# A change to a kernel

A Trainium2 kernel in raw Bass. Each change is traced through the code before it is run; then its result is given, and at the end why.

## The inputs

From the reference program:

~~~python
kernel_name = 'mk_vit_tower_d4_tok_img1024_r4_225faa'
~~~

The reference program's inputs, by name, type and shape:

~~~text
x: float32 [32, 3, 96, 96]
L0_tok_weight: float32 [256, 768]
L0_tok_class_token: float32 [1, 1, 256]
L0_tok_pos_embedding: float32 [1, 1, 256]
L0_attn_Wq: float32 [256, 256]
L0_attn_Wk: float32 [256, 256]
L0_attn_Wv: float32 [256, 256]
L0_attn_u: float32 [16, 16]
L0_attn_v: float32 [16, 16]
L0_attn_Wo: float32 [256, 256]
L0_attn_bo: float32 [256]
L0_ffn_w1: float32 [1024, 256]
L0_ffn_conv_w: float32 [1024, 1, 3]
L0_ffn_conv_b: float32 [1024]
L0_ffn_w2: float32 [256, 1024]
L1_attn_W1: float32 [256, 256]
L1_attn_b1: float32 [256]
L1_attn_W2: float32 [16, 256]
L1_attn_b2: float32 [16]
L1_attn_W3: float32 [16, 256]
L1_attn_b3: float32 [16]
L1_attn_A: float32 [256, 16]
L1_ffn_W1: float32 [4, 256, 1024]
L1_ffn_b1: float32 [4, 1024]
L1_ffn_W2: float32 [4, 1024, 256]
L1_ffn_b2: float32 [4, 256]
L1_ffn_Wu: float32 [256, 1]
L1_ffn_bu: float32 [1]
L2_attn_W_in: float32 [256, 1024]
L2_attn_conv_w: float32 [4, 1, 512]
L2_attn_conv_b: float32 [512]
L2_attn_W_x: float32 [512, 96]
L2_attn_W_dt: float32 [64, 512]
L2_attn_b_dt: float32 [512]
L2_attn_A_log: float32 [512, 16]
L2_attn_D: float32 [512]
L2_attn_W_out: float32 [512, 256]
L2_ffn_router_w: float32 [256, 16]
L2_ffn_gate_w: float32 [16, 256, 256]
L2_ffn_up_w: float32 [16, 256, 256]
L2_ffn_down_w: float32 [16, 256, 256]
L3_attn_w_ln1: float32 [256]
L3_attn_w_ln2: float32 [256]
L3_attn_W_qkvz: float32 [256, 3072]
L3_attn_W_ba: float32 [256, 16]
L3_attn_conv_w: float32 [2048, 4]
L3_attn_dt_bias: float32 [8]
L3_attn_A_log: float32 [8]
L3_attn_gate_norm_w: float32 [128]
L3_attn_W_out: float32 [1024, 256]
L3_attn_W_router: float32 [256, 8]
L3_attn_W_gate_e: float32 [8, 256, 128]
L3_attn_W_up_e: float32 [8, 256, 128]
L3_attn_W_down_e: float32 [8, 128, 256]
L3_ffn_w_ln1: float32 [256]
L3_ffn_Wq: float32 [256, 1024]
L3_ffn_Wkva: float32 [256, 64]
L3_ffn_Wkvb: float32 [32, 512]
L3_ffn_Wo: float32 [1024, 256]
L3_ffn_w_ln2: float32 [256]
L3_ffn_Wgate: float32 [256, 8]
L3_ffn_expert_bias: float32 [8]
L3_ffn_Wg: float32 [8, 256, 128]
L3_ffn_Wu: float32 [8, 256, 128]
L3_ffn_Wd: float32 [8, 128, 256]
L3_ffn_sWg: float32 [1, 256, 128]
L3_ffn_sWu: float32 [1, 256, 128]
L3_ffn_sWd: float32 [1, 128, 256]
~~~

## The kernel

This version passes the check below. Parts that the changes do not touch are left out, as marked.

~~~python
import math
from contextlib import ExitStack
import concourse.bass as bass
import numpy as np
from concourse import mybir
ALU = mybir.AluOpType
ACT = mybir.ActivationFunctionType
F32 = mybir.dt.float32
F32R = mybir.dt.float32r
BF16 = mybir.dt.bfloat16
U32 = mybir.dt.uint32
X = mybir.AxisListType.X
P = 128
B, S, D = 32, 37, 256
G = 3
TT = G * S
NT = 11
T = NT * TT
# ... lines 19 to 21 left out
BANK = 512
ROWS = [(0, 96), (96, TT)]
# ... lines 24 to 39 left out
    def sb(name, shape, dt=F32):
        return stack.enter_context(nc.sbuf_tensor(name, shape, dt))
# ... lines 42 to 44 left out
def chain(eng, sem, at=0):
    n = [0]
    def link(ins):
        n[0] += 1
        ins.then_inc(sem, 1)
        eng.wait_ge(sem, at + n[0] + 1)
    link.count = lambda: n[0]
# ... lines 52 to 59 left out
def norm_transpose(nc, name, h, xT, ident, eps, center, w_dram=None, w_plus=0.0, x_tok=None, turn=True,
                   loads=(), ahead=(), arms=()):
    with ExitStack() as stack:
        sb, ps = bufs(nc, stack)
        s = sems(nc, stack, " ".join(f"{name}_{x}" for x in (
# ... lines 65 to 75 left out
        pt = ps(f"{name}_pt", [P, KC * NCH, BANK])
# ... lines 77 to 81 left out
        def _(sp):
# ... lines 83 to 88 left out
            if loads:
                sp.wait_ge(s["loaded"], 16 * len(loads) + 1)
# ... lines 91 to 175 left out
def stage_tok(nc, d, h, ident):
    DIN = 768
    NK = DIN // P
    with ExitStack() as stack:
        sb, ps = bufs(nc, stack)
# ... lines 181 to 207 left out
        pt = [ps(f"tok_pt{u}", [P, 1024], BF16) for u in range(2)]
# ... lines 209 to 289 left out
        def _(dve):
# ... lines 291 to 294 left out
            def weights():
                dve.wait_ge(s["tok_wtot"], 1)
                link(nc.vector.tensor_scalar(wmean[:, :], pw[:, 0:1], 1.0 / (D * DIN), 1e-5, ALU.mult, ALU.max))
                link(nc.vector.reciprocal(wscale[:, :], wmean[:, :]))
                wf = w[:, :, :]
                link(nc.vector.tensor_scalar(wf, wf, wscale[:, 0:1], None, ALU.mult))
                link(nc.vector.tensor_scalar(wf, wf, ROUND, -ROUND, ALU.add, ALU.add))
                nc.vector.tensor_scalar(wq[:, :, :], wf, 1.0, -1.0, ALU.min, ALU.max).then_inc(s["tok_wq_ready"], 1)
# ... lines 303 to 357 left out
def stage_attn0(nc, d, h, xT, ident):
# ... lines 359 to 364 left out
    with ExitStack() as stack:
        sb, ps = bufs(nc, stack)
# ... lines 367 to 576 left out
        with ExitStack() as inner:
            sb2, ps2 = bufs(nc, inner)
            U = 2 * NT
# ... lines 580 to 656 left out
            def _(act):
# ... lines 658 to 666 left out
                def weights(u):
                    act.wait_ge(s["turned"], u + 1)
                    if u >= 2:
                        act.wait_ge(s["mix"], u - 1)
                    nc.scalar.activation(pT[:, u % 2, :, :].rearrange("p j t -> p (j t)"), psT[0:PR, u % 2, 0:4 * TT],
                                         ACT.Copy).then_inc(s["pT"], 1)
# ... lines 673 to 744 left out
def stage_ffn0(nc, d, h, xT, ident):
    F = 1024
# ... lines 747 to 755 left out
        sb, ps = bufs(nc, stack)
# ... lines 757 to 1008 left out
                nc.vector.tensor_scalar(one, one, ROUND, -ROUND, ALU.add, ALU.add).then_inc(s["whole"], 1)
# ... lines 1010 to 1090 left out
GROUPS = [(0, 4), (4, 8), (8, NT)]
# ... lines 1092 to 1095 left out
def gate1(nc, d, h, xT, ident, ahead):
    N = 16
    W = D + 2 * N
    with ExitStack() as stack:
        sb, ps = bufs(nc, stack)
# ... lines 1101 to 1108 left out
        (w, bias, _), loads = linear(sb, "gp", d["g_w"], W, d["g_bias"])
        pt = ps("g_pt", [P, KC * NCH, BANK])
# ... lines 1111 to 1120 left out
        def _(sp):
            for dst, src in loads:
                sp.dma_start(dst, src).then_inc(s["w_in"], 16)
# ... lines 1124 to 1133 left out
        def _(pe):
            norm_turn(nc, pe, s, x, ident, lambda g, k: pt[:, KC * g + k, :])
            pe.wait_ge(s["w_in"], 32)
# ... lines 1137 to 1205 left out
def norm_dve(nc, dve, s, link, h, xn, small, eps, center, w=None, w_plus=0.0, scale=1.0):
# ... lines 1207 to 1257 left out
def norm_turn(nc, pe, s, xn, ident, at, filled=6):
# ... lines 1259 to 1278 left out
def normed_experts(nc, name, h, acc, xT, ident, eps, center, w_norm, w_plus, w_dram, E, U, FC, gated, layer, extra,
                   loads, up_bias=None, w0=None, w0_in=None):
    I = FC * P
# ... lines 1282 to 1289 left out
    RB = min(2, (U + 1) // 2)
# ... lines 1291 to 1295 left out
    with ExitStack() as stack:
        sb, ps = bufs(nc, stack)
# ... lines 1298 to 1322 left out
        if gated:
            m8 = sb(f"{name}_m8b", [TT, NT, 8])
            idx = sb(f"{name}_idxb", [TT, NT, 8], U32)
            pick = sb(f"{name}_pick", [TT, NT, 2])
# ... lines 1327 to 1351 left out
        def slot(t, u, g):
# ... lines 1353 to 1355 left out
        def _(sp):
# ... lines 1357 to 1365 left out
            def fetch(i, u):
                r, q = raw(i, u)
                sp.wait_ge(s[f"split{r}"], q + 1)
                sp.dma_start(w[r][:, :], w_dram[span(i * U + u, 1)].rearrange("a p w -> p (a w)")
                             ).then_inc(s[f"w{r}"], 16)
# ... lines 1371 to 1377 left out
        def _(pool):
# ... lines 1379 to 1392 left out
            if acc is not h:
                for t in range(NT):
                    nc.gpsimd.tensor_tensor(acc[:, t, :], acc[:, t, :], h[:, t, :], ALU.add).then_inc(n["base"], 1)
# ... lines 1396 to 1398 left out
        def _(pe):
            norm_turn(nc, pe, n, xn, ident, turned)
            pe.wait_ge(n["armed"], 1)
            def router():
                pe.wait_ge(n["loaded"], 16 * len(loads))
# ... lines 1404 to 1482 left out
        def _(act):
            norm_act(nc, act, n, h, xn, small, center)
            act.wait_ge(n["armed"], 1)
            def weights(i, u):
                r, q = raw(i, u)
                act.wait_ge(s[f"w{r}"], (q + (r > 0)) * 16 + 1)
                if L:
                    act.wait_ge(s[f"used{u}"], i + 1)
                nc.scalar.activation(wh[u][:, :], w[r][:, :], ACT.Copy).then_inc(s[f"wh{r}"], 1)
# ... lines 1492 to 1557 left out
        def _(dve):
# ... lines 1559 to 1590 left out
            def scores():
                dve.wait_ge(n["logit_mm"], 1)
                nc.vector.tensor_tensor(logits[:, :, :],
                                        po[0:TT, 0, 0:NT * RN].rearrange("p (t e) -> p t e", e=RN),
                                        rbias[:, :].unsqueeze(1).broadcast_to(wide), ALU.add).then_inc(n["logit"], 1)
# ... lines 1596 to 1696 left out
            if acc is not h:
                dve.wait_ge(n["base"], NT)
# ... lines 1699 to 1704 left out
def turned_experts(nc, d, h, xT, ident, w0, w0_in):
    E, FC = 4, 8
    I = FC * P
# ... lines 1708 to 1715 left out
    with ExitStack() as stack:
        sb, ps = bufs(nc, stack)
# ... lines 1718 to 1732 left out
        rank = sb("e_rank", [P, 2, E, S])
# ... lines 1734 to 1739 left out
        def back(t):
            b, half = divmod(t, 2)
            return (pu[:, b, :] if b < 2 else acc[:, b - 2, :])[:, half * D:(half + 1) * D]
# ... lines 1743 to 1749 left out
        def _(sp):
            sp.dma_start(wu[:, :, :], d["e_wu"]).then_inc(n["c_in"], 16)
            sp.dma_start(b1[:, :], d["e_b1"]).then_inc(n["c_in"], 16)
            sp.dma_start(rank[:, :, :, :], d["e_rank"]).then_inc(n["c_in"], 16)
            for e in range(1, E):
                sp.wait_ge(n["wl"], 4 * e)
                sp.dma_start(w0[:, :], d["e_w"][e]).then_inc(n["w_in"], 16)
# ... lines 1757 to 1766 left out
        def _(pe):
# ... lines 1768 to 1826 left out
            for t in range(NT):
# ... lines 1828 to 1836 left out
                if t % 2 or t == NT - 1:
                    last.then_inc(n["back"], 1)
        @block.scalar
        def _(act):
# ... lines 1841 to 1870 left out
            for m in range(M):
# ... lines 1872 to 1875 left out
                if m % FC == FC - 1:
                    high(m)
                    if g == 1 and e + 1 < E:
                        act.wait_ge(n["w_in"], 16 * (e + 1))
# ... lines 1880 to 1885 left out
        def _(dve):
# ... lines 1887 to 1955 left out
            for t in range(0, NT, 2):
                dve.wait_ge(n["back"], t // 2 + 1)
                for i in range(t, min(t + 2, NT)):
                    rows = min(TT, TV - i * TT)
                    nc.vector.tensor_tensor(h[0:rows, i, :], h[0:rows, i, :], back(i)[0:rows, :], ALU.add
# ... lines 1961 to 1963 left out
        sb, ps = bufs(nc, stack)
# ... lines 1965 to 1968 left out
def layout_l1(i, o):
    o["g_w"] = cols(np.concatenate([i[f"L1_attn_W{n}"].T for n in (1, 2, 3)], 1), KC)
    o["g_bias"] = rep(np.concatenate([i[f"L1_attn_b{n}"] for n in (1, 2, 3)]))
    o["e_wu"] = np.repeat(cols(i["L1_ffn_Wu"], KC), P, 2)
    rank = (np.arange(4)[:, None] - np.arange(S)[None, :]) % 4
    o["e_rank"] = np.broadcast_to(np.stack([rank, 1.0 / (rank + 1.0)]).astype(np.float32), (P, 2, 4, S))
    o["e_w"] = np.concatenate([up_cols(i["L1_ffn_W1"]), up_cols(i["L1_ffn_W2"])], 2)
    o["e_b1"] = np.concatenate([i["L1_ffn_b1"].reshape(4 * 8, P).T,
                                i["L1_ffn_b2"].reshape(4, KC, P).transpose(2, 1, 0).reshape(P, KC * 4),
                                rep(i["L1_ffn_bu"], P)], 1)
def up_cols(w):
    e, k, n = w.shape
    return w.reshape(e, k // P, P, n).transpose(0, 2, 1, 3).reshape(e, P, -1)
def stage_scan(nc, d, h, xT, ident):
    DI, R, N, K = 512, 64, 16, 4
# ... lines 1984 to 1986 left out
    with ExitStack() as stack:
        sb, ps = bufs(nc, stack)
        sg = fresh(nc, stack, " ".join(f"s_{x}" for x in (
            NORM_SEMS + " w_in a_in in edge a_exp px_mm wide tap0 taps xc res_mm res_done dbl_mm dbl dt_mm pre "
            "pre_act abs e one ef ln bc_out w_out " + " ".join(f"bc{m}" for m in range(N))).split()))
# ... lines 1992 to 2001 left out
        bc_dram = nc.dram_tensor("s_bc", (NCH, N, 2, CH), F32, kind="Internal").ap()
# ... lines 2003 to 2006 left out
        with ExitStack() as inner:
            sb2, ps2 = bufs(nc, inner)
            w_in = sb2("s_w_in", [P, KC, 2 * DI])
# ... lines 2010 to 2014 left out
            xdbl = sb2("s_xdbl", [R + 2 * N, T])
# ... lines 2016 to 2020 left out
            acc = [one[:, :, :].rearrange("p t x -> p (t x)")[:, k * T:(k + 1) * T].rearrange("p (b j) -> p b j", j=S)
# ... lines 2022 to 2030 left out
            def _(sp):
                sp.dma_start(a[:, :, :], d["s_a"]).then_inc(sg["a_in"], 16)
                sp.dma_start(w_in[:, :, :], d["s_w_in"]).then_inc(sg["w_in"], 16)
# ... lines 2034 to 2046 left out
            def _(pe):
                norm_turn(nc, pe, sg, xn, ident, lambda g, k: pp[:, KC * g + k, :])
                pe.wait_ge(sg["w_in"], 16)
                def project(j, t, bank):
                    for k in range(KC):
                        last = nc.tensor.matmul(pp[:, bank, 0:CH], w_in[:, k, j * P:(j + 1) * P],
# ... lines 2053 to 2228 left out
        with ExitStack() as inner:
# ... lines 2230 to 2245 left out
            ycol = sb2("c_ycol", [P, C, T])
# ... lines 2247 to 2251 left out
            def slot(t, n):
# ... lines 2253 to 2268 left out
            def _(act):
                act.wait_ge(s["c_zero"], 2)
                for k, (u, n) in enumerate(at):
# ... lines 2272 to 2279 left out
                    nc.scalar.activation(da[k % 2][:, 0:HW].rearrange("p (b j) -> p b j", j=S)[:, :, 0:1],
                                         zero[:, :].unsqueeze(2), ACT.Copy).then_inc(s["c_da"], 1)
# ... lines 2282 to 2308 left out
            def _(pe):
                def project(t, n):
# ... lines 2311 to 2313 left out
                    for c in range(C):
                        last = nc.tensor.matmul(slot(t, n), ycol[:, c, n * TT:(n + 1) * TT], w_out[:, c, :],
# ... lines 2316 to 2339 left out
            def _(dve):
                def add(n):
                    t = max(x for x in range(NCH) if done[x] <= n)
                    dve.wait_ge(s["c_out_mm"], min(n + 2 - (n - done[t]) % 2, done[t + 1]) + 1)
                    nc.vector.tensor_tensor(h[:, n, :], h[:, n, :], slot(t, n), ALU.add).then_inc(s["c_out"], 1)
# ... lines 2345 to 2380 left out
def layout_scan(i, o):
# ... lines 2382 to 2384 left out
    o["s_cw"] = i["L2_attn_conv_w"].reshape(4, 4, P).transpose(2, 1, 0)
    o["s_cb"] = i["L2_attn_conv_b"].reshape(4, P).T
    o["s_b_dt"] = i["L2_attn_b_dt"].reshape(4, P).T
    o["s_a"] = i["L2_attn_A_log"].reshape(4, P, 16).transpose(1, 2, 0)
    o["s_d"] = i["L2_attn_D"].reshape(4, P).T
    o["s_w_out"] = cols(i["L2_attn_W_out"], 4)
def router(sb, name, w_dram, bias_dram, iota_dram, E):
    layer, loads = linear(sb, name, w_dram, E, bias_dram)
# ... lines 2393 to 2399 stand in the diff
    return made
def capacity_experts(nc, d, x, xT, layer, tables, w, w_in, w_dram, h, ident):
    E, F, J = 16, 2, 3
    I = F * P
    UPW = 2 * KC * I
    WC = UPW + F * D
# ... lines 2406 to 2420 stand in the diff
        m8 = sb("mt_m8b", [TT, NT, 8])
        idx = sb("mt_idxb", [TT, NT, 8], U32)
        pick = sb("mt_pick", [TT, NT, 2])
        hot = sb("mt_hotb", [TT, NT, 2, E])
        ids = sb("mt_idsb", [TT, NT, 2, E])
        hotT = sb("mt_hotT", [2 * E, T])
        cum = sb("mt_cumb", [2 * E, T])
        one = sb("mt_one", [2 * E, T])
        rank = sb("mt_rankb", [TT, NT, 2])
        match = sb("mt_matchb", [TT, 2 * NT, CAP])
# ... lines 2431 to 2438 stand in the diff
        xh = [sb(f"me_xh{b}", [P, KC, CW], F32R) for b in range(2)]
        xl = [sb(f"me_xl{b}", [P, KC, CW], F32R) for b in range(2)]
        sg = [sb(f"me_sg{b}", [P, CW]) for b in range(4)]
        hh = [sb(f"me_hh{b}", [P, F, CW], F32R) for b in range(2)]
        hl = [sb(f"me_hl{b}", [P, F, CW], F32R) for b in range(2)]
        y = [sb(f"me_yb{b}", [P, J, D]) for b in range(2)]
        spent = match[:, :, :].rearrange("p n c -> p (n c)")[:, 0:NT * D].rearrange("p (t n) -> p t n", n=D)
        yg = [x[:, :, :], spent]
        pt = ps("me_pt", [P, KC, BANK])
        pu = [ps(f"me_pu{f}", [P, 2, BANK]) for f in range(F)]
        po = ps("me_po", [P, 2 * BANK])
        turned = [pu[0][:, 0, :], pu[0][:, 1, :], pu[1][:, 0, :]]
# ... lines 2451 to 2475 stand in the diff
                if e >= 3:
                    act.wait_ge(s["me_down_mm"], e - 3 + 2)
                act.wait_ge(w_in[e % RB], (e // RB + 1) * 16 + 1)
                nc.scalar.activation(wh[e % 3][:, :], w[e % RB][:, :], ACT.Copy).then_inc(s["me_hi"], 1)
            def high_x(e):
# ... lines 2481 to 2483 left out
                nc.scalar.activation(xh[e % 2][:, :, :], pt[:, :, 0:CW], ACT.Copy).then_inc(s["me_xh"], 1)
# ... lines 2485 to 2500 left out
            for e in range(-1, E - 1):
                if e + 2 < E:
                    if e < 0:
                        high_x(0)
                    high_x(e + 2)
                for f in range(F):
                    hidden(e + 1, f)
# ... lines 2508 to 2513 stand in the diff
            for b in range(2):
                nc.gpsimd.memset(y[b][:, :, :], 0.0).then_inc(s["me_zero"], 1)
            def fetch(e):
                if e >= XB:
                    pool.wait_ge(s["me_xt_mm"], e - XB + 2)
                for j in range(J):
                    nc.gpsimd.indirect_dma_start(
# ... lines 2521 to 2539 stand in the diff
                for k in range(KC):
                    last = nc.tensor.matmul(po[0:TT, t * E:(t + 1) * E], xT[:, k, t * TT:(t + 1) * TT], w_r[:, k, :],
                                            start=(k == 0), stop=(k == KC - 1))
            last.then_inc(s["mt_logit_mm"], 1)
# ... lines 2544 to 2550 left out
            for t in range(NT):
                last = nc.tensor.matmul(po[0:TT, 2 * t:2 * t + 2], cum[:, t * TT:(t + 1) * TT], sel[:, :],
# ... lines 2553 to 2555 left out
            for k in range(2):
                for t in range(NT):
                    pe.wait_ge(s["mt_match"], k * NT + t + 2)
                    last = nc.tensor.matmul(pt[0:E, 0, k * CAP:(k + 1) * CAP], ids[:, t, k, :],
                                            match[:, k * NT + t, :], start=(t == 0), stop=(t == NT - 1))
            last.then_inc(s["mt_table_mm"], 1)
            pe.wait_ge(s["mt_table"], 2)
            for j in range(J):
                last = nc.tensor.transpose(pt[0:PASS, 1, j * E:(j + 1) * E], table[:, j:CW:J], ident[0:E, 0:E])
            last.then_inc(s["mt_table_turned"], 1)
            def turn(e):
                pe.wait_ge(g[f"me_x{e % XB}"], (e // XB + 1) * J * 16)
# ... lines 2568 to 2574 stand in the diff
                                                   ident[0:PASS, 0:PASS])
                last.then_inc(s["me_xt_mm"], 1)
            def up(e, f):
                n = F * e + f
# ... lines 2579 to 2592 left out
            def down(e):
                pe.wait_ge(s["me_low"], F * (e + 1) + 1)
                if e:
                    pe.wait_ge(s["me_y"], e + 1)
                for j in range(J):
                    o = po[0:PASS, j * D:(j + 1) * D]
# ... lines 2599 to 2619 left out
        def _(dve):
# ... lines 2621 to 2625 left out
            link(nc.vector.tensor_tensor(logits[:, :, :], po[0:TT, 0:NT * E].rearrange("p (t n) -> p t n", n=E),
                                         bias_r[:, :].unsqueeze(1).broadcast_to(wide), ALU.add))
            link(nc.vector.tensor_reduce(mx[:, :], logits[:, :, :], X, ALU.max))
            nc.vector.tensor_tensor(p[:, :, :], logits[:, :, :], mx[:, :].unsqueeze(2).broadcast_to(wide),
# ... lines 2630 to 2633 left out
            link(nc.vector.tensor_tensor(p[:, :, :], p[:, :, :], mx[:, :].unsqueeze(2).broadcast_to(wide), ALU.mult))
# ... lines 2635 to 2640 left out
            last.then_inc(s["mt_idx"], 1)
            dve.wait_ge(s["mt_idx"], 2)
            link(nc.vector.tensor_copy(pick[:, :, :], idx[:, :, 0:2]))
            for k in range(2):
                last = nc.vector.tensor_tensor(hot[:, :, k, :], pick[:, :, k:k + 1].broadcast_to(wide),
                                               iota[:, :].unsqueeze(1).broadcast_to(wide), ALU.is_equal)
            last.then_inc(s["mt_hot"], 1)
            dve.wait_ge(s["mt_hot"], 2)
            nc.vector.tensor_tensor(ids[:, :, :, :].rearrange("p t k e -> p t (k e)"),
# ... lines 2650 to 2657 stand in the diff
            link(last)
            link(nc.vector.tensor_tensor_scan(cum[:, :], one[:, :], hotT[:, :], 0.0, ALU.mult, ALU.add))
            nc.vector.tensor_tensor(cum[:, :], cum[:, :], hotT[:, :], ALU.mult).then_inc(s["mt_rank"], 1)
            dve.wait_ge(s["mt_rank_mm"], 2)
            link(nc.vector.tensor_copy(rank[:, :, :].rearrange("p t k -> p (t k)"), po[0:TT, 0:2 * NT]))
            for k in range(2):
                for t in range(NT):
                    nc.vector.tensor_scalar(match[:, k * NT + t, :], ranks[:, :], rank[:, t, k:k + 1], None,
                                            ALU.is_equal).then_inc(s["mt_match"], 1)
# ... lines 2667 to 2680 stand in the diff
                                        ).then_inc(s["me_split"], 1)
            def low_x(e):
                dve.wait_ge(s["me_xh"], e + 2)
                nc.vector.tensor_tensor(xl[e % 2][:, :, :], pt[:, :, 0:CW], xh[e % 2][:, :, :].bitcast(F32),
# ... lines 2685 to 2691 left out
                n = F * e + f
                dve.wait_ge(s["me_high"], n + 2)
                nc.vector.tensor_tensor(hl[e % 2][:, f, :], sg[n % 4][:, :], hh[e % 2][:, f, :].bitcast(F32),
                                        ALU.subtract).then_inc(s["me_low"], 1)
# ... lines 2696 to 2702 stand in the diff
                low_weights(e)
            for e in range(-1, E):
                if e + 2 < E:
                    if e < 0:
# ... lines 2707 to 2712 left out
                    evict(e)
                if e + 1 < E:
                    product(e + 1, 1)
                    low(e + 1, 1)
# ... lines 2717 to 2723 stand in the diff
            for t in range(NT):
                if t + 1 < NT:
                    first(t + 1)
                dve.wait_ge(s["me_half"], t + 2)
                nc.vector.scalar_tensor_tensor(h[:, t, :], yg[1][:, t, :], w2[:, t, 1:2], h[:, t, :], ALU.mult, ALU.add
                                               ).then_inc(s["me_sum"], 1)
def stage_moe2(nc, d, h, xT, ident):
    E, RB = 16, 8
    with ExitStack() as stack:
# ... lines 2733 to 2743 stand in the diff
        w_in = [s[f"m_w_in{b}"] for b in range(RB)]
# ... lines 2745 to 2760 stand in the diff
        "do_sq do_ms do_r do_g do_core do_c_mm do_c do_out_mm do_h do_v do_pow do_clear do_rq")
def stage_delta(nc, d, x, h, xT, ident):
    HK, HV, DK, K = 4, 8, 128, 4
    CV = 2 * HK + HV
    NQ = 2 * HK
    SP = S + K - 1
    PAD = T // NCH // S * SP
    W2 = HK * TT
    with ExitStack() as stack:
        sb, ps = bufs(nc, stack)
        mix = sb("d_mix", [P, CV, T])
# ... lines 2772 to 2779 left out
        late = armed(nc, stack, LATE + " ".join([""] + [f"da_out{r}" for r in range(AM)]
                                                + [f"do_z_io{r}" for r in range(ZR)] + [f"do_t{i}" for i in range(NT)]))
        a_dram = nc.dram_tensor("d_a", (B + 1, HV, S, S), F32, kind="Internal").ap()
        t_dram = nc.dram_tensor("d_t", (B + 1, HV, S, S), F32, kind="Internal").ap()
        b_dram = nc.dram_tensor("d_b", (2, B + 1, HV, S), F32, kind="Internal").ap()
        z_dram = nc.dram_tensor("d_z", (NT, TT, HV * DK), F32, kind="Internal").ap()
        with ExitStack() as inner:
            sb2, ps2 = bufs(nc, inner)
            s = fresh(nc, inner, " ".join(f"dn_{k}" for k in NORM_SEMS.split()) + " dc_loaded dc_one_var dc_one_rstd "
# ... lines 2789 to 2793 left out
            (w_ba, b_ba, _), loads = linear(sb2, "dp", d["d_w_ba"], 2 * HV, d["d_b_ba"])
# ... lines 2795 to 2807 left out
            squared = sb2("dc_sqb", [P, SQ, T])
# ... lines 2809 to 2820 left out
            sequences = xT[:, :, 0:T].rearrange("p k (b j) -> p k b j", j=S)
# ... lines 2822 to 2824 left out
            def _(sp):
                sp.dma_start(wn[:, :], d["d_ln1"]).then_inc(nm["w_loaded"], 16)
                for dst, src in loads:
# ... lines 2828 to 2836 left out
            def _(pe):
# ... lines 2838 to 2866 left out
                pe.wait_ge(s["dc_loaded"], 16 * len(loads))
# ... lines 2868 to 2942 left out
            def _(pool):
# ... lines 2944 to 2948 left out
                for c in range(CV):
# ... lines 2950 to 2959 left out
                    if 0 <= k < HK:
                        pool.wait_ge(s["dc_ss"], 1)
                        one = ss[:, :, k:k + 1]
                        nc.gpsimd.tensor_tensor(one, one, half[:, 0:1].unsqueeze(1).broadcast_to([TT, NT, 1]), ALU.pow).then_inc(s["dc_r"], 1)
                arm(nc, late)
            @block.vector
            def _(dve):
# ... lines 2967 to 2975 left out
                def decay():
# ... lines 2977 to 2982 left out
                    link(nc.vector.tensor_tensor(g[:, :, :], ln[:, :, :],
                                                 al[:, :].unsqueeze(1).broadcast_to([TT, NT, HV]), ALU.mult))
# ... lines 2985 to 3009 left out
                nc.vector.tensor_tensor(ba[:, :, :], pb[0:TT, 0:NT * 2 * HV].rearrange("p (t n) -> p t n", n=2 * HV),
                                        b_ba[:, :].unsqueeze(1).broadcast_to([TT, NT, 2 * HV]), ALU.add
                                        ).then_inc(s["dc_ba"], 1)
                for c in range(CV):
# ... lines 3014 to 3020 left out
                    if c == CV - 2:
# ... lines 3022 to 3024 left out
                        link(nc.vector.tensor_tensor(two, bk[:, :, 1, :].rearrange("p t (c r) -> p t c r", r=2),
                                                     ss[:, :, 0:HK].unsqueeze(3).broadcast_to([TT, NT, HK, 2]), ALU.mult))
# ... lines 3027 to 3029 left out
        with ExitStack() as inner:
# ... lines 3031 to 3049 left out
            bT = tT[1][0:2 * HV, :, :].rearrange("p i j -> p (i j)")[:, 0:T]
# ... lines 3051 to 3065 left out
            def uses(slot, ring, upto):
                return len(range(slot, upto, ring))
            @block.sync
            def _(sp):
# ... lines 3070 to 3080 left out
                def load_z(i):
# ... lines 3082 to 3087 left out
                    for lo, hi in ROWS:
# ... lines 3089 to 3144 left out
            def _(pool):
                for i in range(NT):
# ... lines 3147 to 3149 left out
                    nc.gpsimd.tensor_tensor(gm[u], g[:, i, :].unsqueeze(2).broadcast_to(wide),
# ... lines 3151 to 3153 left out
                    nc.gpsimd.tensor_tensor(rm[u], ss[:, i, 0:HK].unsqueeze(2).broadcast_to([TT, HK, TT]),
# ... lines 3155 to 3162 left out
                nc.gpsimd.tensor_tensor(ss[:, :, HK:], ss[:, :, HK:],
                                        half[:, 0:HK].unsqueeze(1).broadcast_to([TT, NT, HK]), ALU.pow).then_inc(s["do_rq"], 1)
# ... lines 3165 to 3168 left out
                for i in range(NT):
# ... lines 3170 to 3173 left out
                    nc.gpsimd.tensor_tensor(two, two, rq[:, i, :].unsqueeze(2).broadcast_to([TT, HK, 2]), ALU.mult
# ... lines 3175 to 3442 left out
def stage_moe3(nc, d, h, xT, ident, acc):
    with ExitStack() as stack:
        sb, ps = bufs(nc, stack)
        E = 8
        layer, iota, loads = router(sb, "dr", d["d_router"], d["m_zero"][:, 0:E], d["m_iota"][:, 0:E], E)
        normed_experts(nc, "de", h, acc, xT, ident, 1e-6, False, d["d_ln2"], 1.0, d["d_w_e"], E, E, 1, True, layer,
                       iota, loads)
def layout_delta(i, o):
    f = np.float32
    o["d_ln1"] = i["L3_attn_w_ln1"].reshape(KC, P).T
    o["d_ln2"] = i["L3_attn_w_ln2"].reshape(KC, P).T
    o["d_w_ba"] = cols(i["L3_attn_W_ba"], KC)
    o["d_b_ba"] = rep(np.concatenate([np.zeros(8, f), i["L3_attn_dt_bias"]]))
    w = i["L3_attn_W_qkvz"]
    o["d_w_qkv"] = w[:, :2048].reshape(KC, P, 16, P).transpose(2, 1, 0, 3).reshape(16, P, KC * P)
    o["d_w_z"] = cols(w[:, 2048:], KC)
    o["d_cw"] = i["L3_attn_conv_w"].reshape(16, P, 4).transpose(1, 0, 2)
    o["d_a_log"] = rep(i["L3_attn_A_log"])
    a = np.arange(TT)[:, None]
    b = np.arange(TT)[None, :]
    same = a // S == b // S
    o["d_masks"] = np.stack([same & (a <= b), same & (a > b)], 1).astype(f)
    o["d_w_out"] = cols(i["L3_attn_W_out"], 8)
    o["d_gw"] = i["L3_attn_gate_norm_w"].reshape(P, 1)
    o["d_router"] = cols(i["L3_attn_W_router"], KC)
    o["d_w_e"] = np.concatenate([up_cols(i[f"L3_attn_W_{n}_e"]) for n in ("gate", "up", "down")], 2)
def latent_attention(nc, d, h, r, xT, ident):
# ... lines 3470 to 3477 left out
    with ExitStack() as stack:
        sb, ps = bufs(nc, stack)
        n = fresh(nc, stack, " ".join(f"lp_{x}" for x in (
            NORM_SEMS + " fold_in in neg_in zero fold_mm fold wv_mm wv mm raw rot lat_mm lat one_var one_rstd one_shift "
            "r " + " ".join(f"swap{k}" for k in range(RING))).split()))
        n = {k[3:]: v for k, v in n.items()}
        s = fresh(nc, stack, " ".join(f"la_{x}" for x in (
# ... lines 3485 to 3491 left out
        with ExitStack() as inner:
# ... lines 3493 to 3506 left out
            pt = ps2("lp_pt", [P, KC * NCH, BANK])
# ... lines 3508 to 3537 left out
            def _(pe):
# ... lines 3539 to 3544 left out
                norm_turn(nc, pe, n, xn, ident, lambda g, k: pt[:, KC * g + k, :], 2)
                pe.wait_ge(n["in"], 48)
                for j in range(JOBS):
                    for g, (lo, hi) in enumerate(COLS):
# ... lines 3549 to 3557 left out
                        for k in range(KC):
                            w = wkva[:, k, :] if j == 0 else wq[:, k, (j - 1) * P:j * P]
                            last = nc.tensor.matmul(pt[:, j % 2 * NCH + g, 0:hi - lo], w, xT[:, k, lo:hi],
# ... lines 3561 to 3578 left out
            def _(act):
# ... lines 3580 to 3589 left out
                for g, (a, b) in enumerate(GROUPS):
                    act.wait_ge(n["turned"], KC * (g + 1))
                    nc.scalar.activation(xT[:, 1, a * TT:b * TT], pt[:, KC * g + 1, 0:(b - a) * TT], ACT.Copy,
                                         scale=wn[:, 1:2]).then_inc(n["xt_act"], 1)
                def raws(j):
# ... lines 3595 to 3597 left out
                    src = pt[:, j % 2 * NCH:(j % 2 + 1) * NCH, :]
# ... lines 3599 to 3623 left out
            def _(dve):
                link = chain(dve, n["v"], -1)
                norm_dve(nc, dve, n, link, h, xn, small, E1 * E2, True, wn, 0.0, 1.0 + E2)
                for g, (a, b) in enumerate(GROUPS):
                    dve.wait_ge(n["turned"], KC * g + 1)
                    nc.vector.tensor_scalar(xT[:, 0, a * TT:b * TT], pt[:, KC * g, 0:(b - a) * TT], wn[:, 0:1], None,
# ... lines 3630 to 3653 left out
        with ExitStack() as inner:
            sb2, ps2 = bufs(nc, inner)
            U = B // 4
# ... lines 3657 to 3729 left out
            def _(act):
# ... lines 3731 to 3739 left out
                def weights(b):
                    act.wait_ge(s["turned"], b + 1)
                    if b >= 2:
                        act.wait_ge(s["mix"], b - 1)
                    nc.scalar.activation(pT[:, b % 2, :], psT[0:HD + S, b % 2, 0:NG * TT], ACT.Copy
                                         ).then_inc(s["pT"], 1)
# ... lines 3746 to 3754 left out
                weights(0)
                weights(1)
                exps(1)
                for b in range(B):
                    if b + 2 < B:
                        weights(b + 2)
# ... lines 3761 to 3768 left out
            def _(dve):
                link = chain(dve, s["v"], -1)
                def softmax(u):
# ... lines 3772 to 3776 left out
                    nc.vector.tensor_tensor(
                        mm, psS[0:TT, u % 2 * 2:u % 2 * 2 + 2, 0:4 * NG * S].rearrange("p a (x j) -> p x a j", j=S),
                        neg[:, :].unsqueeze(1).unsqueeze(1).broadcast_to([TT, 4 * NG, 2, S]), ALU.add
# ... lines 3780 to 3783 left out
                    nc.vector.tensor_tensor(flat, flat, top.unsqueeze(2).broadcast_to([TT, 8 * NG, S]), ALU.subtract
                                            ).then_inc(s["max"], 1)
                def normed(u):
# ... lines 3787 to 3791 left out
                    nc.vector.tensor_tensor(ee, ee, tot.unsqueeze(2).broadcast_to([TT, 8 * NG, S]), ALU.mult
# ... lines 3793 to 3810 left out
def stage_moe4(nc, d, h, xT, ident, acc):
    with ExitStack() as stack:
        sb, ps = bufs(nc, stack)
        E = 8
        layer, iota, loads = router(sb, "lr", d["l_router"], d["l_bias"], d["m_iota"][:, 0:E], E)
        normed_experts(nc, "le", h, acc, xT, ident, 1e-5, False, d["l_ln2"], 0.0, d["l_w_e"], E + 1, E + 1, 1, True,
                       layer, iota, loads)
def stage_l7(nc, d, h, xT, ident):
    with ExitStack() as stack:
        sb, _ = bufs(nc, stack)
# ... lines 3821 to 3823 left out
def layout_mla(i, o):
    f = np.float32
    o["l_ln1"] = i["L3_ffn_w_ln1"].reshape(KC, P).T
    o["l_ln2"] = i["L3_ffn_w_ln2"].reshape(KC, P).T
    pairs = np.concatenate([np.arange(0, 32, 2), np.arange(1, 32, 2)])
    order = np.concatenate([np.arange(32), 32 + pairs])
    wq = i["L3_ffn_Wq"].reshape(D, 16, 64)[:, :, order]
    o["l_wq"] = cols(wq.reshape(D, 1024), KC)
    wkva = i["L3_ffn_Wkva"][:, order]
    o["l_wkva"] = cols(np.concatenate([wkva, wkva], 1), KC)
    heads = np.array([[8 * (j % 2) + 2 * g + j // 2 for j in range(4)] for g in range(4)])
    o["l_wqT"] = wq[:, heads, 0:32].transpose(2, 3, 1, 0).reshape(P, 4, D)
    kvb = i["L3_ffn_Wkvb"].reshape(32, 16, 32)
# ... lines 3837 to 3839 left out
    o["l_wkb"] = wkb.reshape(P, 4, P)
    o["l_wo"] = i["L3_ffn_Wo"].reshape(16, 64, D)[heads, :32].transpose(1, 2, 0, 3).reshape(P, 4, D)
    freq = 1.0 / 100000.0 ** (np.arange(0, 32, 2, dtype=np.float32) / 32)
    p = np.arange(P)
    rope = (p % 64 >= 32)[:, None]
    ang = np.arange(S)[None, :] * freq[p % 16][:, None]
    sign = np.where(p % 32 < 16, -1, 1)[:, None]
    o["l_tab"] = np.stack([np.where(rope, np.cos(ang), 1), np.where(rope, sign * np.sin(ang), 0)], 1).astype(f)
    pos = np.arange(TT) % S
    o["l_neg"] = np.where(np.arange(S)[None, :] <= pos[:, None], 0, -1e30).astype(f)
    o["l_router"] = cols(i["L3_ffn_Wgate"], KC)
    o["l_bias"] = rep(i["L3_ffn_expert_bias"])
# ... lines 3852 to 3856 left out
        sb, _ = bufs(nc, stack)
# ... lines 3858 to 3864 left out
def cols(a, k):
    return a.reshape(k, -1, a.shape[1]).transpose(1, 0, 2)
def rep(a, n=TT):
    return np.broadcast_to(a.reshape(1, -1), (n, a.size))
def tiles(a):
    return a.reshape(NT, TT, -1).transpose(1, 0, 2)
def layout(i):
# ... lines 3872 to 3874 left out
    pat[:B, 1:] = i["x"].reshape(B, 3, 6, 16, 6, 16).transpose(0, 2, 4, 3, 5, 1).reshape(B, 36, 768)
    o["patches"] = tiles(pat.reshape(T, 768))
    first = np.zeros((G, S, D), f)
    first[:, 0] = i["L0_tok_class_token"].reshape(D)
    o["tok_first"] = first.reshape(TT, D)
    o["tok_pos"] = rep(i["L0_tok_pos_embedding"])
    o["tok_w"] = cols(i["L0_tok_weight"].T, 6)
    for g in LAYOUTS:
        g(i, o)
    return {k: np.ascontiguousarray(v) for k, v in o.items()}
def build(nc, d, out, stages=None, h0=None):
    with ExitStack() as stack:
        sb, _ = bufs(nc, stack)
# ... lines 3888 to 3895 stand in the diff
            @block.gpsimd
            def _(pool):
                nc.gpsimd.memset(xT[:, :, T:], 0.0)
                nc.gpsimd.memset(ident[:, :], 0.0).then_inc(s["start_zero"], 1)
                pool.wait_ge(s["start_zero"], 2)
                nc.gpsimd.affine_select(out=ident[:, :], in_=ident[:, :], compare_op=ALU.not_equal, fill=1.0,
                                        base=0, pattern=[[-1, P]], channel_multiplier=1).then_inc(s["start_ident"], 1)
# ... lines 3903 to 3911 left out
        with ExitStack() as s1:
# ... lines 3913 to 3916 left out
            def _(sp):
                n = NT - 1
                tiled = flat[0:n * TT, :].rearrange("(t p) d -> p t d", p=TT)
                for lo, hi in ROWS:
# ... lines 3921 to 3925 left out
def kernel(**inputs):
# ... lines 3927 to 3930 left out
    for name, a in layout({k: np.asarray(v) for k, v in inputs.items()}).items():
        arrays[f"in_{name}"] = a
        d[name] = nc.dram_tensor(f"in_{name}", a.shape, mybir.dt.from_np(a.dtype), kind="ExternalInput").ap()
    out = nc.dram_tensor("out_0", (B, S, D), F32, kind="ExternalOutput").ap()
# ... lines 3935 to 3937 left out
~~~

## The check

Each version is built for the chip and then run in the instruction-level simulator with its race detector on. The run must end, and the outputs must be finite and agree with the reference within bounds. A version can fail by a data race, a semaphore race, a deadlock, NaN or inf, wrong values, a read of memory that it has not written, or a refusal by the build. The simulator fills memory that was never written with NaN and refuses most reads of bytes that still belong to an earlier tile.

## Change 1, to the kernel above

~~~diff
--- before.py
+++ after.py
@@ -2393,7 +2393,7 @@
     iota = sb(f"{name}_iota", [TT, E])
     return layer, iota, loads + [(iota[:, :], iota_dram)]
 PASS, CAP = 124, max(1, math.ceil(B * S * 2 / 16 * 1.25))
-SLOTS = 384
+ZERO, YROWS = 3 * P * 7, 3 * P * 9
 def pool_dma_sems(nc, stack, names):
     made = {n: nc.alloc_semaphore(n) for n in names.split()}
     stack.callback(lambda: nc.clear_and_free_semaphores(list(made.values())))
@@ -2406,15 +2406,15 @@
     CW = J * PASS
     RB, XB, LEAD = len(w), 4, 4
     w_r, bias_r, _ = layer
-    iota, base, sel, ranks, token = tables
+    iota, offs, unused, sel, ranks, token = tables
     with ExitStack() as stack:
         sb, ps = bufs(nc, stack)
         s = sems(nc, stack, "mt_x_out mt_logit_mm mt_v mt_max mt_exp mt_hot mt_turned mt_rank mt_rank_mm mt_ids mt_m8 "
-                            "mt_idx mt_match mt_table_mm mt_table mt_table_turned mt_rows mt_slots mt_spare "
+                            "mt_idx mt_match mt_table_mm mt_table mt_table_turned mt_rows mt_dest "
                             "me_hi me_split me_xt_mm me_xh me_xl me_up_mm me_act me_prod me_high me_low me_down_mm "
-                            "me_y me_zero me_half me_sum me_y_out0 me_y_out1")
+                            "me_y me_zero me_zeroed me_half me_sum " + " ".join(f"me_back{n}" for n in range(len(GROUPS))))
         g = pool_dma_sems(nc, stack, " ".join(f"me_x{b}" for b in range(XB)) + " "
-                          + " ".join(f"me_g{t}" for t in range(NT)))
+                          + "me_out0 me_out1")
         logits = sb("mt_logits", [TT, NT, E])
         mx = sb("mt_mx", [TT, NT])
         p = sb("mt_p", [TT, NT, E])
@@ -2431,8 +2431,8 @@
         table = sb("mt_tableb", [E, CW])
         rows = sb("mt_rowsb", [P, J, E], U32)
         w2 = sb("mt_w2", [TT, NT, 2])
-        slot = sb("mt_slotb", [TT, NT, 2])
-        slot_idx = sb("mt_slot_idx", [TT, NT, 2], U32)
+        where = sb("mt_whereb", [P, J, E])
+        dest = sb("mt_destb", [P, J, E], U32)
         wh = [sb(f"me_wh{b}", [P, WC], F32R) for b in range(3)]
         wl = [sb(f"me_wl{b}", [P, WC], F32R) for b in range(3)]
         xe = [sb(f"me_xe{b}", [P, J, D]) for b in range(XB)]
@@ -2451,25 +2451,34 @@
         block = stack.enter_context(nc.Block())
         def slots(j):
             return slice(j * PASS, (j + 1) * PASS)
+        def back(eng, k):
+            for b in range(2):
+                eng.wait_ge(g[f"me_out{b}"], E // 2 * J * 16)
+            for n, (a, b) in enumerate(GROUPS):
+                for lo, hi in ROWS:
+                    at = k * (T + 1) + 1
+                    eng.dma_start(yg[k][lo:hi, a:b, :],
+                                  d["ys"][at:at + T].rearrange("(t p) n -> p t n", p=TT)[lo:hi, a:b]
+                                  ).then_inc(s[f"me_back{n}"], 16)
         @block.sync
         def _(sp):
             def weights(e):
                 if e >= RB:
                     sp.wait_ge(s["me_split"], e - RB + 2)
                 sp.dma_start(w[e % RB][:, :], w_dram[e]).then_inc(w_in[e % RB], 16)
-            def store(e):
-                sp.wait_ge(s["me_y"], e + 2)
-                sp.dma_start(d["ys"][e * SLOTS:(e + 1) * SLOTS, :].rearrange("(p j) n -> p j n", j=J),
-                             y[e % 2][:, :, :]).then_inc(s[f"me_y_out{e % 2}"], 16)
             for lo, hi in ROWS:
-                sp.dma_start(d["xs"].rearrange("(t p) n -> p t n", p=TT)[lo:hi], x[lo:hi, :, :]
+                sp.dma_start(d["xs"][1:T + 1].rearrange("(t p) n -> p t n", p=TT)[lo:hi], x[lo:hi, :, :]
                              ).then_inc(s["mt_x_out"], 16)
             for e in range(LEAD, RB):
                 weights(e)
-            for e in range(E):
-                if e + RB < E:
-                    weights(e + RB)
-                store(e)
+            sp.wait_ge(s["me_zero"], 4)
+            sp.dma_start(d["xs"][0:1, :], y[0][0:1, 0, :]).then_inc(s["me_zeroed"], 16)
+            sp.dma_start(d["ys"][0:ZERO].rearrange("(p a j) n -> p a (j n)", p=P, j=J),
+                         y[0][:, :, :].rearrange("p j n -> p (j n)").unsqueeze(1).broadcast_to([P, ZERO // (P * J), J * D])
+                         ).then_inc(s["me_zeroed"], 16)
+            for e in range(RB, E):
+                weights(e)
+            back(sp, 0)
         @block.scalar
         def _(act):
             def high_weights(e):
@@ -2508,6 +2517,7 @@
                     high(e + 1, f)
                 if 0 <= e and e + 3 < E:
                     high_weights(e + 3)
+            back(act, 1)
         @block.gpsimd
         def _(pool):
             nc.gpsimd.memset(table[:, :], 0.0).then_inc(s["me_zero"], 1)
@@ -2521,19 +2531,23 @@
                         out=xe[e % XB][:, j, :], out_offset=None, in_=d["xs"],
                         in_offset=bass.IndirectOffsetOnAxis(ap=rows[:, j, e:e + 1], axis=0)
                         ).then_inc(g[f"me_x{e % XB}"], 16)
+            def scatter(e):
+                if e == 0:
+                    pool.wait_ge(s["mt_dest"], 2)
+                pool.wait_ge(s["me_y"], e + 2)
+                for j in range(J):
+                    nc.gpsimd.indirect_dma_start(
+                        out=d["ys"], out_offset=bass.IndirectOffsetOnAxis(ap=dest[:, j, e:e + 1], axis=0),
+                        in_=y[e % 2][:, j, :], in_offset=None).then_inc(g[f"me_out{e % 2}"], 16)
             pool.wait_ge(s["mt_x_out"], 33)
+            pool.wait_ge(s["me_zeroed"], 33)
             pool.wait_ge(s["mt_rows"], 2)
+            for e in range(XB):
+                fetch(e)
             for e in range(E):
-                fetch(e)
-            pool.wait_ge(s["mt_slots"], 2)
-            for b in range(2):
-                pool.wait_ge(s[f"me_y_out{b}"], E // 2 * 16 + 1)
-            for t in range(NT):
-                for k in range(2):
-                    nc.gpsimd.indirect_dma_start(
-                        out=yg[k][:, t, :], out_offset=None, in_=d["ys"],
-                        in_offset=bass.IndirectOffsetOnAxis(ap=slot_idx[:, t, k:k + 1], axis=0)
-                        ).then_inc(g[f"me_g{t}"], 16)
+                if e + XB < E:
+                    fetch(e + XB)
+                scatter(e)
         @block.tensor
         def _(pe):
             for t in range(NT):
@@ -2568,7 +2582,7 @@
                 if e:
                     pe.wait_ge(s["me_xl"], e + 1)
                 else:
-                    pe.wait_ge(s["mt_rows"], 2)
+                    pe.wait_ge(s["mt_dest"], 2)
                 for j in range(J):
                     for k in range(KC):
                         last = nc.tensor.transpose(pt[:, k, slots(j)], xe[e % XB][0:PASS, j, k * P:(k + 1) * P],
@@ -2650,8 +2664,6 @@
                                     hot[:, :, :, :].rearrange("p t k e -> p t (k e)"),
                                     token[:, :].unsqueeze(2).broadcast_to([TT, NT, 2 * E]), ALU.mult
                                     ).then_inc(s["mt_ids"], 1)
-            link(nc.vector.scalar_tensor_tensor(slot[:, :, :], pick[:, :, :], float(SLOTS),
-                                                base[:, :].unsqueeze(1).broadcast_to([TT, NT, 2]), ALU.mult, ALU.add))
             for n, (a, b) in enumerate(GROUPS):
                 dve.wait_ge(s["mt_turned"], n + 2)
                 last = nc.vector.tensor_copy(hotT[:, a * TT:b * TT], turned[n][0:2 * E, 0:(b - a) * TT])
@@ -2667,14 +2679,19 @@
             dve.wait_ge(s["me_zero"], 4)
             dve.wait_ge(s["mt_table_mm"], 2)
             nc.vector.tensor_copy(table[:, 0:2 * CAP], pt[0:E, 0, 0:2 * CAP]).then_inc(s["mt_table"], 1)
-            link(nc.vector.scalar_tensor_tensor(slot[:, :, :], rank[:, :, :], float(CAP), slot[:, :, :], ALU.min,
-                                                ALU.add))
-            nc.vector.tensor_copy(slot_idx[:, :, :], slot[:, :, :]).then_inc(s["mt_slots"], 1)
             link(nc.vector.scalar_tensor_tensor(w2[:, :, :], rank[:, :, :], float(CAP), m8[:, :, 0:2], ALU.is_le,
                                                 ALU.mult))
             dve.wait_ge(s["mt_table_turned"], 2)
             nc.vector.tensor_copy(rows[0:PASS, :, :].rearrange("p j e -> p (j e)"), pt[0:PASS, 1, 0:J * E]
                                   ).then_inc(s["mt_rows"], 1)
+            ids_at = pt[0:PASS, 1, 0:J * E].rearrange("p (j e) -> p j e", e=E)
+            link(nc.vector.tensor_copy(where[96:P, :, :], unused[96:P, :, :]))
+            link(nc.vector.scalar_tensor_tensor(where[0:PASS, :, :], ids_at, 0.0, unused[0:PASS, :, :], ALU.is_equal,
+                                                ALU.mult))
+            link(nc.vector.tensor_tensor(where[0:PASS, :, :], ids_at, where[0:PASS, :, :], ALU.add))
+            link(nc.vector.tensor_tensor(where[0:PASS, :, :], where[0:PASS, :, :],
+                                         offs[0:PASS, :].unsqueeze(2).broadcast_to([PASS, J, E]), ALU.add))
+            nc.vector.tensor_copy(dest[:, :, :], where[:, :, :]).then_inc(s["mt_dest"], 1)
             def low_weights(e):
                 dve.wait_ge(s["me_hi"], e + 2)
                 nc.vector.tensor_tensor(wl[e % 3][:, :], w[e % RB][:, :], wh[e % 3][:, :].bitcast(F32), ALU.subtract
@@ -2696,7 +2713,9 @@
             def evict(e):
                 dve.wait_ge(s["me_down_mm"], e + 2)
                 if e >= 2:
-                    dve.wait_ge(s[f"me_y_out{e % 2}"], e // 2 * 16 + 1)
+                    dve.wait_ge(g[f"me_out{e % 2}"], e // 2 * J * 16)
+                else:
+                    dve.wait_ge(s["me_zeroed"], 33)
                 nc.vector.tensor_copy(y[e % 2][0:PASS, :, :].rearrange("p j n -> p (j n)"), po[0:PASS, 0:J * D]
                                       ).then_inc(s["me_y"], 1)
             for e in range(3):
@@ -2717,7 +2736,8 @@
                 if 0 <= e and e + 3 < E:
                     low_weights(e + 3)
             def first(t):
-                dve.wait_ge(g[f"me_g{t}"], 32)
+                n = max(k for k in range(len(GROUPS)) if GROUPS[k][0] <= t)
+                dve.wait_ge(s[f"me_back{n}"], 4 * 16 + 1)
                 nc.vector.scalar_tensor_tensor(h[:, t, :], yg[0][:, t, :], w2[:, t, 0:1], h[:, t, :], ALU.mult, ALU.add
                                                ).then_inc(s["me_half"], 1)
             first(0)
@@ -2733,11 +2753,12 @@
         sb, _ = bufs(nc, stack)
         layer, loads = linear(sb, "mp", d["m_router"], E, d["m_zero"])
         iota = sb("m_iotab", [TT, E])
-        base = sb("m_baseb", [TT, 2])
+        offs = sb("m_offsb", [P, 3])
+        unused = sb("m_unusedb", [P, 3, E])
         sel = sb("m_selb", [2 * E, 2])
         ranks = sb("m_ranksb", [TT, CAP])
         token = sb("m_tokenb", [TT, NT])
-        loads += [(iota[:, :], d["m_iota"]), (base[:, :], d["m_base"]), (sel[:, :], d["m_sel"]),
+        loads += [(iota[:, :], d["m_iota"]), (offs[:, :], d["m_offs"]), (unused[:, :, :], d["m_unused"]), (sel[:, :], d["m_sel"]),
                   (ranks[:, :], d["m_ranks"]), (token[:, :], d["m_token"])]
         w = [sb(f"m_wb{b}", [P, 3 * KC * 2 * P]) for b in range(RB)]
         s = sems(nc, stack, " ".join(f"m_w_in{b}" for b in range(RB)))
@@ -2745,16 +2766,18 @@
         x = sb("m_x", [TT, NT, D])
         norm_transpose(nc, "mn", h, xT, ident, 1e-5, True, x_tok=x, loads=loads,
                        ahead=[(w[b][:, :], d["m_w"][b], w_in[b]) for b in range(4)])
-        capacity_experts(nc, d, x, xT, layer, (iota, base, sel, ranks, token), w, w_in, d["m_w"], h, ident)
+        capacity_experts(nc, d, x, xT, layer, (iota, offs, unused, sel, ranks, token), w, w_in, d["m_w"], h, ident)
 def layout_moe2(i, o):
     f = np.float32
     o["m_router"] = cols(i["L2_ffn_router_w"], KC)
     o["m_zero"] = rep(np.zeros(16, f))
     o["m_iota"] = rep(np.arange(16, dtype=f))
-    o["m_base"] = rep(np.array([-1, CAP - 1], f))
+    o["m_offs"] = ((np.arange(3 * P) >= CAP) * f(T + 1)).astype(f).reshape(P, 3)
+    at = np.arange(3 * P).reshape(P, 3, 1) + 3 * P * (np.arange(16) % 2) + 2 * (T + 1)
+    o["m_unused"] = np.where(np.arange(P)[:, None, None] < PASS, at - o["m_offs"][:, :, None], at).astype(f)
     o["m_sel"] = (np.arange(32)[:, None] // 16 == np.arange(2)).astype(f)
     o["m_ranks"] = rep(np.arange(1, CAP + 1, dtype=f))
-    o["m_token"] = (np.arange(TT)[:, None] + TT * np.arange(NT)[None, :]).astype(f)
+    o["m_token"] = (1 + np.arange(TT)[:, None] + TT * np.arange(NT)[None, :]).astype(f)
     o["m_w"] = np.concatenate([up_cols(i[f"L2_ffn_{n}_w"]) for n in ("gate", "up", "down")], 2)
 LATE = ("da_gm da_rm da_dec_mm da_kk_mm da_exp da_mask da_kept da_p da_bt_mm da_bt da_b_out di_b_in di_a0 di_a1 "
         "di_zero di_v di_done di_out0 di_out1 do_wz_in do_wo_in do_wo do_v_mm do_vb do_u_mm do_u do_o_mm do_z_mm do_z "
@@ -3888,8 +3911,8 @@
         h = sb("h", [TT, NT, D])
         xT = sb("xT", [P, KC, T + 1])
         ident = sb("ident", [P, P])
-        d["xs"] = nc.dram_tensor("m_xs", (T, D), F32, kind="Internal").ap()
-        d["ys"] = nc.dram_tensor("m_ys", (16 * SLOTS, D), F32, kind="Internal").ap()
+        d["xs"] = nc.dram_tensor("m_xs", (T + 1, D), F32, kind="Internal").ap()
+        d["ys"] = nc.dram_tensor("m_ys", (YROWS, D), F32, kind="Internal").ap()
         with ExitStack() as s0:
             s = sems(nc, s0, "start_zero start_ident start_h0")
             block = s0.enter_context(nc.Block())
~~~

### Trace

1. Diff in order.
- Constants: `SLOTS` becomes `ZERO, YROWS`. With P=128 these are 2688 and 3456. T=1221, CAP=185, J=3, PASS=124, CW=372.
- Tables: `base` is replaced by `offs` [P,3] and `unused` [P,3,16].
- Semaphores: out go `mt_slots`, `mt_spare`, `me_y_out*` and 11 `me_g*`. In come `mt_dest`, `me_zeroed`, `me_back0..2` and pool semaphores `me_out0/1`.
- Tiles: `slot`, `slot_idx` become `where`, `dest` [P,3,16].
- sync: `store` is gone; xs moves to rows 1..T; two zeroing DMAs are added, then `back(sp, 0)`.
- scalar: `back(act, 1)` at the end.
- gpsimd: gathers of ys are gone; `scatter(e)` is added, and fetches run XB ahead.
- tensor: `turn(0)` waits `mt_dest`.
- vector: `slot` arithmetic is gone, `where`/`dest` added; `evict` and `first` waits change.
- layout: `m_offs`, `m_unused`, `m_token` plus 1. xs has T+1 rows, ys YROWS.

2. Addresses. The table is turned from `table[:, j:CW:J]`, so `rows[p,j,e]` is slot 3p+j. `m_offs` is 1222 where 3p+j >= 185, the second-choice half. For a used slot `where` = 0 + id + offs, with id in 1..1221: rows 1..1221 for k=0 and 1223..2443 for k=1. `back` starts at `k * (T + 1) + 1`, so 1..1221 and 1223..2443. These agree.

3. Empty slots. Id 0 gives `is_equal` 1, so `where` = unused + 0 + offs = at, with at = 3p+j + 384*(e%2) + 2444. Range: 2444..2827 for even e and 2828..3211 for odd e, below 3456. Slots 370 and 371 stay zero from the memset of `table`. Partitions 124..127 come from `where[96:P]`, where `m_unused` holds plain `at`. The next instruction rewrites 96..123, and `link` waits between the two. All values are exact in fp32 and convert to U32.

4. Is a destination repeated? Within one DMA j is fixed, so empty slots differ by 3 per partition, and a token's k-th choice occupies one slot of one expert. The Trainium skill's DMA page requires unique indices within one scatter; they are unique. Between DMAs: experts 0 and 2 can both write row 2444+200. `scatter(2)` waits `me_y` 4, which `evict(2)` raises after `g["me_out0"] >= 1*3*16` = 48, that is after all three scatters of expert 0 landed. Experts e and e+1 use separate bands. For e=15, evict waits 7*48 = 336, scatters 1,3,...,13. Ordered.

5. Are the ys rows that are read all written? Zeroing covers 0..2687: view (p=128, a=7, j=3), source `y[0]` broadcast to [P,7,768]. Shapes match, and a source may repeat. Reads reach 2443. Dropped tokens therefore read 0, and `w2` is 0 for them as well. Rows above 2687 are never read.

6. Zeroing against its neighbours. sp waits `me_zero` 4: starting level 1 plus three memsets (table and both y). The two DMAs take `me_zeroed` to 33. Pool waits 33 before fetching or scattering, so xs[0] and ys zeros precede every indirect access. `evict(0)` and `evict(1)` wait 33 before overwriting y. The sync queue's order is not needed.

7. Gather. xs row 0 is zero and tokens are at 1..1221; `m_token` is 1 + p + 111t. xs stores give 2*16+1 = 33, waited by pool. Source and index agree.

8. PSUM. `ids_at` reads pt bank 1 after `mt_rows` has been raised. Could `turn(0)` overwrite it? Its wait moved to `mt_dest` 2, raised by the copy after all linked `where` instructions. Later turns follow `turn(0)` on PE. Each new vector instruction has one PSUM input. Where both inputs are SBUF they start at partition 0, and the 96-start copy stays in one quadrant.

9. Removed waits. The first `slot` link stood before the hotT copies, which read PSUM after `mt_turned`; they do not use `slot`. The second fed `slot_idx` only. `w2` keeps its link. `chain` counts its own links, so four new and two fewer remain consistent there; an absolute wait on `mt_v` by another engine would be in omitted lines and is not assumed.

10. Pool order for deadlock. Fetches 0..3 have no `me_xt_mm` wait. At e=0: `fetch(4)` waits `me_xt_mm` 2 (turn 0), then scatter(0) waits `me_y` 2. At e=1: `fetch(5)` needs turn 1, then scatter(1). `evict(2)` needs scatter(0) only, and `down(e)` needs `evict(e-1)`. For e=11 `fetch(15)` needs turn 11; from e=12 only scatters run. Turn e precedes down e and needs no scatter of e, so no cycle appears in the printed lines. `turn(0)` waits `mt_dest`, made by vector work that needs no pool scatter. sp's weights 8..15 wait on `me_split` only, and no one needs `back` before the last evict.

11. `back`. Each `me_out{b}` ends at 8 experts*3*16 = 384, equal to `E // 2 * J * 16`. Pool saw `mt_x_out` 33 before any scatter, so overwriting x (`yg[0]`) follows its store. `spent` overlays `match` (2816 of 4070 floats per partition); PE's table matmul finished before `mt_table_mm`, then `mt_dest`, then scatter, so that write is ordered as well. act reaches the zeroing through pool's `me_zeroed` wait.

12. `me_back{n}` gets 2 ROWS x 2 k = 4 DMAs, 64 + 1 = 65, and `first(t)` waits 65. Two queues share it, but only the full count is awaited, so no partial sum can meet it. Second adds for t follow `first(t)`, whose group wait covers k=1. n for t=4 is 1, for t=10 is 2.

13. Loading. `offs` and `unused` join `loads`; the wait uses `len(loads)`. Shapes (128,3) and (128,3,16) match the tiles. Space: new tiles 192+192+12+192 = 588 B per partition, removed 184 B, about 404 B more. The printed large tiles sum to roughly 206 KB of about 212,800 B, leaving more than 5 KiB, though some tiles are unseen.

14. Weighing. Nothing printed yields a fault. The riskiest new access is the scatter into shared ys rows for empty slots, closed by `dve.wait_ge(g[f"me_out{e % 2}"], e // 2 * J * 16)` together with the e%2 bands. What remains open is whether the race detector takes the real rows of an indirect write; if it took the whole tensor, the three unordered scatters of one expert would be reported as a data race. The forecast is that the version passes.

Verdict before the run: it passes the check (chance of passing: 77 in 100).

### Result

The version passed the check. It also gave the right result on a Trainium2 chip.

## Why change 1 passed

A near version failed with a data race:

~~~text
RaceCondition: Single-core race (core 0)
WRITE(m_ys) without proper synchronization with prior op WRITE(m_ys) that updates me_out0 to 16, but this WRITE only waited on me_out0 >= 0 since its last clear or decrement (48 increments before that are not counted). Both are SDMA packets (numbered per (queue, engine) ring, over the whole run, in the order their producers registered them): prior is packets on SWDGE queue 0 (qPoolDynamic) engines 0,1,2,3,4,5,6,7,15 (#21 on engine 0); current is packets on SWDGE queue 0 (qPoolDynamic) engines 0,1,2,3,4,5,6,7,15 (#22 on engine 0): the two DMAs spray these bytes over their engines differently (o [cut]
[cut]
~~~

From that version to this one (the hunks that bear on the fault; 4 others are left out):

~~~diff
--- before.py
+++ after.py
@@ -2394,5 +2394,5 @@
     return layer, iota, loads + [(iota[:, :], iota_dram)]
 PASS, CAP = 124, max(1, math.ceil(B * S * 2 / 16 * 1.25))
-YROWS = 3 * P * 7
+ZERO, YROWS = 3 * P * 7, 3 * P * 9
 def pool_dma_sems(nc, stack, names):
     made = {n: nc.alloc_semaphore(n) for n in names.split()}
@@ -2685,6 +2685,10 @@
             nc.vector.tensor_copy(rows[0:PASS, :, :].rearrange("p j e -> p (j e)"), pt[0:PASS, 1, 0:J * E]
                                   ).then_inc(s["mt_rows"], 1)
-            link(nc.vector.memset(where[96:P, :, :], 0.0))
-            link(nc.vector.tensor_tensor(where[0:PASS, :, :], pt[0:PASS, 1, 0:J * E].rearrange("p (j e) -> p j e", e=E),
+            ids_at = pt[0:PASS, 1, 0:J * E].rearrange("p (j e) -> p j e", e=E)
+            link(nc.vector.tensor_copy(where[96:P, :, :], unused[96:P, :, :]))
+            link(nc.vector.scalar_tensor_tensor(where[0:PASS, :, :], ids_at, 0.0, unused[0:PASS, :, :], ALU.is_equal,
+                                                ALU.mult))
+            link(nc.vector.tensor_tensor(where[0:PASS, :, :], ids_at, where[0:PASS, :, :], ALU.add))
+            link(nc.vector.tensor_tensor(where[0:PASS, :, :], where[0:PASS, :, :],
                                          offs[0:PASS, :].unsqueeze(2).broadcast_to([PASS, J, E]), ALU.add))
             nc.vector.tensor_copy(dest[:, :, :], where[:, :, :]).then_inc(s["mt_dest"], 1)
@@ -2769,4 +2774,6 @@
     o["m_iota"] = rep(np.arange(16, dtype=f))
     o["m_offs"] = ((np.arange(3 * P) >= CAP) * f(T + 1)).astype(f).reshape(P, 3)
+    at = np.arange(3 * P).reshape(P, 3, 1) + 3 * P * (np.arange(16) % 2) + 2 * (T + 1)
+    o["m_unused"] = np.where(np.arange(P)[:, None, None] < PASS, at - o["m_offs"][:, :, None], at).astype(f)
     o["m_sel"] = (np.arange(32)[:, None] // 16 == np.arange(2)).astype(f)
     o["m_ranks"] = rep(np.arange(1, CAP + 1, dtype=f))
~~~

The place most likely to break is the destination of empty slots. `scatter(e)` issues three indirect writes to `d["ys"]` with no wait between them, so their rows must be disjoint. `unused` provides this: its value is 3p+j + 384*(e%2) + 2444, with `offs` subtracted in the layout for p < 124 and added back on the vector engine. The j writes of one expert never meet, even and odd experts use 2444..2827 and 2828..3211, and reuse two experts later follows `dve.wait_ge(g[f"me_out{e % 2}"], e // 2 * J * 16)`.

The near version lacked `unused`. It added `offs` to id 0, and `nc.vector.memset(where[96:P, :, :], 0.0)` left partitions 124..127 at 0. Every empty slot therefore went to row 0 or 1222, repeated inside a DMA and across DMAs. The message fits: a write of `m_ys` meets a prior write that raised `me_out0` to 16, with only `>= 0` waited. The pair is likely the j=0 and j=1 scatters of expert 0.

The deciding rule comes from the message together with the DMA page: one queue does not order two DMAs that write the same bytes; a completion semaphore does. The page also requires unique indices within one scatter. The near version's shared rows lie outside what `back` reads, so harm to outputs on a chip is unlikely (not run).

The trace in hindsight. The forecast was right. Steps 3 and 4 decided it: the bands 2444..2827 and 2828..3211, the spacing by 3p+j, and the wait of 48 before `evict(2)`. Recounted: 384 per `me_out` semaphore, 336 before the last evict, 65 for `me_back`, 13 on `me_xt_mm` for `fetch(15)`, 588 bytes added and 184 removed. One sentence of step 8 is false as written: it says that each new vector instruction has one PSUM input. Only the two that read `ids_at` do; the two `tensor_copy` calls and the add of `offs` have none. What matters is that none has two, and that holds, so the conclusion stands. 

Step 9 set aside left-out waits on `mt_v`, and step 13's total omitted unseen tiles; the pass settles both for this build. Step 14's open doubt is settled too: the checker goes by the actual rows of an indirect write, since the same three unordered scatters race with shared rows and pass with separate ones.

To carry over. When an indirect scatter gets padding slots, compute the row of each padding slot. If that row is written, the DMA page wants it to differ within one DMA, and it must differ from every other scatter in flight, or a completion wait or an explicit Pool drain must stand between them, even if nobody reads that row.
